# A change to a kernel

A Trainium2 kernel in raw Bass. Each change is traced through the code before it is run; then its result is given, and at the end why.

## The inputs

From the reference program:

~~~python
kernel_name = 'mk_cond_seq_d1_seqx_r4_af4df1'
~~~

The reference program's inputs, by name, type and shape:

~~~text
x: float32 [16, 256, 256]
cond_1024: float32 [16, 256]
L0_cond_ln_g: float32 [256]
L0_cond_ln_b: float32 [256]
L0_cond_Wg: float32 [256, 256]
L0_cond_bg: float32 [256]
L0_cond_Wb: float32 [256, 256]
L0_cond_bb: float32 [256]
L0_cond_Wqkv: float32 [768, 256]
L0_cond_bqkv: float32 [768]
L0_cond_Wp: float32 [256, 256]
L0_cond_bp: float32 [256]
L0_cond_W1: float32 [1024, 256]
L0_cond_b1: float32 [1024]
L0_cond_W2: float32 [256, 1024]
L0_cond_b2: float32 [256]
~~~

## The kernel

This version passes the check below. Parts that the changes do not touch are left out, as marked.

~~~python
from contextlib import ExitStack
import concourse.bass as bass
from concourse import mybir
F32 = mybir.dt.float32
F32R = mybir.dt.float32r
F16 = mybir.dt.float16
BF16 = mybir.dt.bfloat16
ALU = mybir.AluOpType
ACT = mybir.ActivationFunctionType
AX = mybir.AxisListType
P = 128
B, N, D, H = 16, 256, 256, 16
HD = D // H
KT = D // P
TT = N // P
HH = H // 2
EPS = 1e-5
MAX_ROW = P - 2
PART_ROW = (0, 4, 1, 5)
VC = 2 * HD
PV_SLOTS = (10, 2)
Q_SLOTS, K_SLOTS, V_SLOTS, P_SLOTS = (0, 1, 3, 4), (4, 5, 5, 6), (7, 7, 8, 8), (12, 13, 14, 15)
S_MT1, S_AH, S_MT0, S_XT = 1, 10, 9, 10
S_QH, S_KH, S_VH = 5, 7, 9
WARM = (10, 4, 4, 4)
V_FIRST = ((4, 5, 6, 6), (9, 10, 11, 12))
X_FIRST = 10
PIECE = 2
NSTK = 8
NX = 6
S_O1, S_O0 = 3, 12
def cond_block(nc, x, condT, vectors, WgT, WbT, WqkvT, WpT, bp, out):
    gb_dram = nc.dram_tensor("gb_rows", (B, 2 * D), F32, kind="Internal").ap()
    with ExitStack() as ctx:
        def sb(name, shape, dt=F32):
            return ctx.enter_context(nc.sbuf_tensor(name, shape, dt))
        def pb(name):
            return ctx.enter_context(nc.psum_tensor(name, [P, 512], F32))
        def sem(name):
            return ctx.enter_context(nc.semaphore(name))
        wqkv = sb("wqkv", [P, KT, 3 * D])
# ... lines 42 to 44 left out
        wp_h = sb("wp_h", [P, KT, D], F32R)
        wp_l = sb("wp_l", [P, KT, D], F32R)
        wg = sb("wg", [P, KT, D])
# ... lines 48 to 55 left out
        ident = sb("ident", [P, P])
# ... lines 57 to 80 left out
        m_l = sb("m_l", [HH * TT, 2, P], F32R)
        p32 = sb("p32", [P, H, KT * N])
        oT = sb("oT", [P, 2, 2 * N])
        rec = sb("rec", [P, TT, HH, 1])
        o_rows = sb("o_rows", [P, 2, N])
        o_sums, att = wg, wqkv[:, :, 0:D]
        aT_h = sb("aT_h", [P, KT, N], F32R)
        aT_l = sb("aT_l", [P, KT, N], F32R)
        gb = sb("gb", [P, 2, 2 * D])
# ... lines 90 to 95 left out
        sa_ps = [pb("sa0"), pb("sa1")]
        pv_ps = [pb("pv0"), pb("pv1")]
        m0, m1 = pb("m0"), pb("m1")
# ... lines 99 to 165 left out
        pv_done = sem("pv_done")
        oT_ready = sem("oT_ready")
        o_in = [sem("o_in0"), sem("o_in1")]
        rec_ready = sem("rec_ready")
        att_ready = sem("att_ready")
        aTh_ready = sem("aTh_ready")
        aTl_ready = sem("aTl_ready")
        proj_done = sem("proj_done")
        h1_ready = sem("h1_ready")
        pvt_done = sem("pvt_done")
        aT1_done = sem("aT1_done")
        aTth_ready = sem("aTth_ready")
        aTtl_ready = sem("aTtl_ready")
        oTt_ready = sem("oTt_ready")
        ot_done = sem("ot_done")
        rect_ready = sem("rect_ready")
# ... lines 182 to 189 left out
        def wait(eng, s, value):
            if value > 0:
                eng.wait_ge(s, value)
        def raw(ap):
            return ap.bitcast(F32)
        def has(a):
            return 0 <= a < B
        def first(a):
            return a == 0
        def half(a):
            return a // 2
        def par(a):
            return a % 2
        def max_sent(a, g):
            return 32 * (half(a) + (1 if g or par(a) else 0)) if a >= 0 else 0
        def xbuf(a):
            return xa[:, a % NX]
        def steps(body, first=-1, last=B - 1):
            for b in range(first, last):
                body(b)
# ... lines 210 to 213 left out
        def _(sp):
# ... lines 215 to 234 left out
                for n in (low, low + 2) if t == 0 else (2 * low, 2 * low + 1):
                    sp.dma_start(raw((qst, kst)[t][PART_ROW[n]:P:P // HD, p, g * HH:(g + 1) * HH, :]),
                                 raw(src)).then_inc(s, 16)
            def send_out(a, g):
                if not has(a):
                    return
                sp.wait_ge(oT_ready, 2 * a + g + 1)
                wait(sp, aTh_ready, 1 * a)
                wait(sp, aTl_ready, 1 * a)
                for n, dst in enumerate((o_rows, o_sums)):
                    sp.dma_start(dst[:, g, :], oT[n:P:2, g, :]).then_inc(o_in[g], 16)
            def stack(a, g):
                if not has(a):
                    return
                for t in range(2):
                    for low in range(2):
                        send(a, g, t, low)
            def step(b):
                if has(b - 1) or has(b) and not first(b):
                    stack(b + 1, 1)
                if has(b + 4) and has(b):
                    wait(sp, xn_ready, 1 * (b + 2) + 1)
                    wait(sp, h1_ready, 1 * (b - 2) + 1)
                    sp.dma_start(xbuf(b + 4), x_t[b + 4]).then_inc(x_in[(b + 4) % 4], 16)
                send_out(b - 1, 1)
                if has(b):
                    stack(b + 2, 0)
                if first(b + 1):
                    for t in range(2):
                        for low in range(2):
                            send(1, 1, t, low)
                if first(b + 1):
                    sp.wait_ge(gbrow_ready, 1)
                    sp.dma_start(gb_dram, gbrow[:]).then_inc(gb_out, 16)
                if has(b - 1):
                    wait(sp, y_ready, 1 * (b - 3) + 1)
                    if first(b - 1):
                        sp.wait_ge(gb_out, 16)
                    sp.dma_start(gb[:, par(b - 1)], gb_dram[b - 1].rearrange("(a n) -> a n", a=1)
                                 .broadcast_to([P, 2 * D])).then_inc(gb_in[par(b - 1)], 16)
                send_out(b, 0)
                if has(b - 2):
                    wait(sp, y_ready, 1 * (b - 2) + 1)
                    sp.dma_start(out_t[b - 2], y[:, par(b - 2)]).then_inc(y_out[par(b - 2)], 16)
# ... lines 279 to 298 left out
        def _(pool):
# ... lines 300 to 303 left out
            def maxima(a, g):
                if not has(a):
                    return
                wait(pool, ml_ready, 2 * a + g + 1)
                p = par(a)
                for r, m in ((0, m_h), (1, m_l)):
                    pool.dma_start(raw(qst[MAX_ROW + r:MAX_ROW + 1 + r, p, g * HH:(g + 1) * HH, :])
                                 .rearrange("a h (t n) -> a (h t) n", t=TT),
                                 raw(m[:, g, :])).then_inc(max_in[g][p], 16)
# ... lines 313 to 319 left out
            def add_bias(a):
                if first(a):
                    pool.wait_ge(bias_ready, 1)
                wait(pool, xn_ready, 1 * a + 1)
                pool.tensor_tensor(xbuf(a), xbuf(a),
                                   bias_b[:].rearrange("p (a n) -> p a n", a=1).broadcast_to([P, TT, D]),
                                   ALU.add).then_inc(xdb_ready, 1)
            def add_beta(a):
                wait(pool, gb_in[par(a)], 16 * (half(a) + 1))
                wait(pool, h1_ready, 1 * a + 1)
                wait(pool, y_ready, 1 * (a - 1) + 1)
                pool.tensor_tensor(h1b[:], h1[:], gb[:, par(a), D:2 * D].rearrange("p (a n) -> p a n", a=1)
                                   .broadcast_to([P, TT, D]), ALU.add).then_inc(h1b_ready, 1)
            def rstd_out(a):
                wait(pool, ln2_step, 4 * a + 3)
                wait(pool, y_ready, 1 * a)
                pool.tensor_tensor(rstd[:, 1], vare[:, 1], minus_half[:, 1], ALU.pow).then_inc(rstd_ready, 1)
            def low_h(a):
                if not has(a):
                    return
                wait(pool, hTh_ready, 1 * a + 1)
                pool.tensor_tensor(hT_l[:, par(a)], hT[:], hT_h[:, par(a)], ALU.subtract).then_inc(hTl_ready, 1)
            def low_att(a):
                wait(pool, aTh_ready, 1 * a + 1)
                pool.tensor_tensor(aT_l[:], o_rows[:], aT_h[:], ALU.subtract).then_inc(aTl_ready, 1)
            def low_full(a, t, ready):
                pool.wait_ge(full_ready, t + 1)
                pool.tensor_tensor(qk_l[:, par(a), t].rearrange("p g n -> p (g n)"), p32[:, H - 2 + t, :],
                                   qk_h[:, par(a), t].rearrange("p g n -> p (g n)"), ALU.subtract).then_inc(ready, 1)
            def step(b):
                for h in range(H):
                    if h == 5 and has(b):
                        one, two = has(b + 3), has(b - 2)
                        if one:
                            wait(pool, v_step, 3 * (b + 3) + 3)
                            wait(pool, xn_ready, 1 * (b + 3))
                        if two:
                            wait(pool, ln2_step, 4 * (b - 2) + 3)
                            wait(pool, y_ready, 1 * (b - 2))
                        which = slice(0 if one else 1, 2 if two else 1)
                        pool.tensor_tensor(rstd[:, which], vare[:, which], minus_half[:, which],
                                           ALU.pow).then_inc(rstd_ready, 1)
                    if first(b + 1) and h == 0:
                        low_full(1, 0, ql_ready)
                        rstd_x(2)
                        norm_x(2)
                    if first(b + 1) and h == 5:
                        low_full(1, 1, kl_ready)
                        pool.wait_ge(wph_ready, 1)
                        pool.tensor_tensor(wp_l[:], wp[:], wp_h[:], ALU.subtract).then_inc(wpl_ready, 1)
                    if h == 3:
                        maxima(b, 1)
                    if h == 10 and has(b - 1):
                        low_att(b - 1)
                    if h == 11 and has(b):
                        maxima(b + 1, 0)
                    if h == 6 and has(b - 2):
                        add_beta(b - 2)
                    if h == 5 and has(b + 3) and has(b):
                        norm_x(b + 3)
                    if h == 0 and has(b - 1):
                        add_bias(b - 1)
                    if h in (13, 14) and b == B - 2:
                        add_bias(b + h - 13)
                    if h == 12:
                        low_h(b + 3)
            def ones_k(p, first_h, last_h):
                for h in range(first_h, last_h, PIECE):
                    o = pool.memset(raw(kst[:, p, h:h + PIECE, :]).rearrange("p h n -> p (h n)"), 1.0)
                return o
# ... lines 390 to 410 left out
            steps(step)
            maxima(B - 1, 1)
            rstd_out(B - 3)
            add_beta(B - 3)
            low_att(B - 2)
            add_beta(B - 2)
            rstd_out(B - 2)
            wait(pool, gb_in[par(B - 1)], 16 * (half(B - 1) + 1))
# ... lines 419 to 423 left out
        def _(act):
# ... lines 425 to 430 left out
            def high_max(a, g, ps):
                wait(act, mT_done, 2 * a + g + 1)
                if a == 1 and g == 0:
                    act.wait_ge(max_first, 32)
                else:
                    wait(act, max_in[g][1 - par(a)], max_sent(a - 1, g))
                nc.scalar.activation(m_h[:, g, :], ps[0:HH * TT, 0:P], ACT.Copy, scale=-1.0).then_inc(mh_ready, 1)
# ... lines 438 to 455 left out
            def high_v(a, ps):
                wait(act, v_done, 1 * a + 1)
                wait(act, pv_done, 2 * (a - 1))
                nc.scalar.activation(v_st[:, par(a), :, :, 0:VC:2],
                                     ps[:].rearrange("p (t h d) -> p t h d", t=TT, h=H),
                                     ACT.Copy).then_inc(v_ready, 1)
            def evict_out(a, g):
                if not has(a):
                    return
                wait(act, pv_done, 2 * a + g + 1)
                wait(act, o_in[g], 32 * a)
                nc.scalar.activation(oT[:, g, :], pv_ps[g][:], ACT.Copy).then_inc(oT_ready, 1)
            def step(b):
                for h in range(H):
                    if h == S_O1:
                        evict_out(b - 1, 1)
# ... lines 472 to 484 left out
                            act.dma_start(raw(qst[MAX_ROW + r:MAX_ROW + 1 + r, 0, 0:HH, :])
                                          .rearrange("a h (t n) -> a (h t) n", t=TT),
                                          raw(m[:, 0, :])).then_inc(max_first, 16)
                    if h == S_AH and has(b - 1):
                        wait(act, att_ready, 2 * (b - 1) + 2)
                        wait(act, proj_done, 1 * (b - 2) + 1)
                        nc.scalar.activation(aT_h[:].rearrange("p k n -> p (k n)"),
                                             o_rows[:].rearrange("p k n -> p (k n)"), ACT.Copy).then_inc(aTh_ready, 1)
                    if h == S_VH and has(b + 1) and has(b - 1):
                        high_v(b + 1, m0)
                    if h == (X_FIRST if first(b + 1) else S_XT) + 1 and has(b + 3):
# ... lines 496 to 574 left out
                nc.scalar.activation(p32[:, h, :], last_st[h % 4][:], ACT.Exp).then_inc(exp_done, 1)
                if h == 1:
                    high_max(B - 1, 1, pv_ps[0])
            act.wait_ge(pvt_done, 1)
            wait(act, o_in[1], 32 * (B - 1))
            nc.scalar.activation(oT[:, 1, 0:N], pv_ps[1][:, 0:N], ACT.Copy).then_inc(oTt_ready, 1)
            act.wait_ge(pvt_done, 2)
            nc.scalar.activation(oT[:, 1, N:2 * N], m0[:, 0:N], ACT.Copy).then_inc(oTt_ready, 1)
            wait(act, att_ready, 2 * B - 1)
            wait(act, proj_done, B - 1)
            nc.scalar.activation(aT_h[:, 0, :], o_rows[:, 0, :], ACT.Copy).then_inc(aTth_ready, 1)
            act.wait_ge(aT1_done, 1)
            nc.scalar.activation(aT_h[:, 1, :], pv_ps[1][:, 0:N], ACT.Copy).then_inc(aTth_ready, 1)
        @block.vector
        def _(dve):
# ... lines 590 to 599 left out
            def low_max(a, g):
                if not has(a):
                    return
                wait(dve, mh_ready, 2 * a + g + 1)
                dve.scalar_tensor_tensor(out=m_l[:, g, :], in0=((pv_ps[1] if first(a) else m1), pv_ps[0])[g][0:HH * TT, 0:P], scalar=-1.0,
                                         in1=m_h[:, g, :], op0=ALU.mult, op1=ALU.subtract).then_inc(ml_ready, 1)
            def normalise(a, g, stage):
                if not has(a):
                    return
                if stage == 0:
                    wait(dve, o_in[g], 32 * (a + 1))
                    dve.reciprocal(o_sums[:, g, :], o_sums[:, g, :]).then_inc(rec_ready, 1)
                if stage == 1:
                    wait(dve, rec_ready, 2 * a + g + 1)
                    dve.tensor_tensor(o_rows[:, g, :], o_rows[:, g, :], o_sums[:, g, :],
                                      ALU.mult).then_inc(att_ready, 1)
            def low_qk(a, t, ps, hi_ready, lo_ready):
                if not has(a):
                    return
                wait(dve, hi_ready, 1 * a + 1)
                if t == 0:
                    wait(dve, stack_in[1][par(a)], 16 * NSTK * half(a))
                    wait(dve, stack_in[0][par(a)], 16 * NSTK * half(a))
                for g in range(KT):
                    o = dve.scalar_tensor_tensor(out=qk_l[:, par(a), t, g, :], in0=ps[:, g * N:(g + 1) * N],
                                                 scalar=vecs[:, 4 + t, g:g + 1], in1=qk_h[:, par(a), t, g, :],
                                                 op0=ALU.add, op1=ALU.subtract)
                o.then_inc(lo_ready, 1)
            def norm1(a, stage):
                if not has(a):
                    return
                if stage == 0:
                    wait(dve, x_in[a % 4], 16 * (a // 4 + 1))
                    for t in range(TT):
                        o = dve.bn_stats(stats[:, t, :], xbuf(a)[:, t, :])
                    o.then_inc(v_step, 1)
                if stage == 1:
                    wait(dve, v_step, 3 * a + 1)
                    wait(dve, xn_ready, 1 * a)
                    dve.memset(pause[:], 0.0)
                    for t in range(TT):
                        o = dve.bn_aggr(mv[:, t, :], stats[:, t, :])
                    o.then_inc(v_step, 1)
                if stage == 2:
                    wait(dve, v_step, 3 * a + 2)
                    dve.tensor_scalar(vare[:, 0], mv[:, :, 1], EPS, None, ALU.add).then_inc(v_step, 1)
                if stage == 3:
                    wait(dve, rstd_ready, 1 * a + 1)
                    wait(dve, xnT_done, 1 * a)
                    for t in range(TT):
                        o = dve.tensor_scalar(xn[:, t, :], xbuf(a)[:, t, :], mv[:, t, 0:1], rstd[:, 0, t:t + 1],
                                              ALU.subtract, ALU.mult)
                    o.then_inc(xn_ready, 1)
# ... lines 653 to 659 left out
            def low_h_direct(a):
                wait(dve, hTh_ready, 1 * a + 1)
                wait(dve, hT_ready, 1 * a + 1)
                dve.tensor_tensor(hT_l[:, par(a)], hT[:], hT_h[:, par(a)], ALU.subtract).then_inc(hTl_ready, 1)
            def residual(a, stage):
                if not has(a):
                    return
                if stage == 0:
                    wait(dve, proj_done, 1 * a + 1)
                    wait(dve, xdb_ready, 1 * a + 1)
                    wait(dve, h1b_ready, 1 * a)
                    dve.tensor_tensor(h1[:].rearrange("p t n -> p (t n)"), m1[:],
                                      xbuf(a).rearrange("p t n -> p (t n)"), ALU.add).then_inc(h1_ready, 1)
                if stage == 1:
                    wait(dve, h1_ready, 1 * a + 1)
                    for t in range(TT):
                        o = dve.bn_stats(stats2[:, t, :], h1[:, t, :])
                    o.then_inc(ln2_step, 1)
                if stage == 2:
                    wait(dve, ln2_step, 4 * a + 1)
                    dve.memset(pause[:], 0.0)
                    for t in range(TT):
                        o = dve.bn_aggr(mv2[:, t, :], stats2[:, t, :])
                    o.then_inc(ln2_step, 1)
                if stage == 3:
                    wait(dve, ln2_step, 4 * a + 2)
                    dve.tensor_scalar(vare[:, 1], mv2[:, :, 1], EPS, None, ALU.add).then_inc(ln2_step, 1)
                if stage == 4:
                    wait(dve, y_out[par(a)], 16 * half(a))
                    wait(dve, gb_in[par(a)], 16 * (half(a) + 1))
                    for t in range(TT):
                        o = dve.scalar_tensor_tensor(out=y[:, par(a), t, :], in0=h1[:, t, :], scalar=mv2[:, t, 0:1],
                                                     in1=gb[:, par(a), 0:D], op0=ALU.subtract, op1=ALU.mult)
                    o.then_inc(ln2_step, 1)
                if stage == 5:
                    wait(dve, ln2_step, 4 * a + 4)
                    wait(dve, rstd_ready, 1 * a + 6)
                    wait(dve, h1b_ready, 1 * a + 1)
                    for t in range(TT):
                        o = dve.scalar_tensor_tensor(out=y[:, par(a), t, :], in0=y[:, par(a), t, :],
                                                     scalar=rstd[:, 1, t:t + 1], in1=h1b[:, t, :],
                                                     op0=ALU.mult, op1=ALU.add)
                    o.then_inc(y_ready, 1)
            def last_out(a, g):
                wait(dve, pv_done, 2 * a + g + 1)
                wait(dve, o_in[g], 32 * a)
                dve.tensor_copy(oT[:, g, :], pv_ps[g][:]).then_inc(oT_ready, 1)
            def last_high_att(a):
                wait(dve, att_ready, 2 * a + 2)
                wait(dve, proj_done, 1 * (a - 1) + 1)
                dve.tensor_copy(aT_h[:], o_rows[:]).then_inc(aTh_ready, 1)
            def low_att_half(k):
                whole = (o_rows[:, 0, :], pv_ps[1][:, 0:N])[k]
                wait(dve, aTth_ready, k + 1)
                dve.tensor_tensor(aT_l[:, k, :], whole, aT_h[:, k, :], ALU.subtract).then_inc(aTtl_ready, 1)
            def normalise_half(c):
                sums = (sa_ps[0], pv_ps[0])[c][:, 0:N].rearrange("p (t h d) -> p t h d", t=TT, h=4)
                wait(dve, ot_done, c + 1)
                dve.reciprocal(rec[:, :, 4 * c:4 * c + 4], sums[:, :, :, 1:2]).then_inc(rect_ready, 1)
                wait(dve, rect_ready, c + 1)
                dve.tensor_tensor(att[:, :, P:2 * P].rearrange("p t (j d c) -> p c t j d", j=4, c=2)[:, c],
                                  sums[:, :, :, 0:VC:2], rec[:, :, 4 * c:4 * c + 4].broadcast_to([P, TT, 4, HD]),
                                  ALU.mult).then_inc(attt_ready, 1)
            def set_up_rows():
                dve.wait_ge(gbrow_done, 1)
                dve.tensor_copy(gbrow[:], pv_ps[0][0:B, :]).then_inc(gbrow_ready, 1)
            def step(b):
                between = {
                    (2, 1): [lambda: low_max(b, 1), lambda: normalise(b - 1, 0, 0)],
                    (3, 0): [lambda: residual(b - 2, 0), lambda: normalise(b - 1, 0, 1), lambda: residual(b - 2, 1)],
                    (4, 0): [lambda: residual(b - 2, 2)],
                    (4, 1): [lambda: residual(b - 2, 3)],
                    (5, 1): [lambda: low_qk(b + 2, 0, m0, qh_ready, ql_ready)],
                    (7, 0): [lambda: normalise(b - 1, 1, 0)],
                    (7, 1): [lambda: low_qk(b + 2, 1, m1, kh_ready, kl_ready)],
                    (8, 0): [lambda: normalise(b - 1, 1, 1)],
                    (9, 1): [lambda: residual(b - 2, 4)],
                    (12, 1): [lambda: norm1(b + 4, 0)],
                    (13, 1): [lambda: norm1(b + 4, 1)],
                    (14, 1): [lambda: norm1(b + 4, 2)],
                    (11, 0): [lambda: low_max(b + 1, 0), lambda: residual(b - 2, 5)],
                }
                if first(b):
                    between[(1, 1)] = between.pop((2, 1))
                if first(b + 1):
                    for slot in ((4, 0), (4, 1), (5, 1), (7, 1), (11, 0)):
                        del between[slot]
                    between[(9, 0)] = [lambda: low_max(0, 0)]
                for h in range(H):
                    for part in between.get((h, 0), []):
                        part()
                    maximum(b + 1, h)
                    for part in between.get((h, 1), []):
                        part()
# ... lines 754 to 795 left out
            steps(step)
            residual(B - 3, 0)
            low_max(B - 1, 1)
            for stage in (1, 2, 3):
                residual(B - 3, stage)
            normalise(B - 2, 0, 0)
            normalise(B - 2, 0, 1)
            last_out(B - 2, 1)
            residual(B - 3, 4)
            normalise(B - 2, 1, 0)
            normalise(B - 2, 1, 1)
            last_high_att(B - 2)
            last_out(B - 1, 0)
            residual(B - 3, 5)
            residual(B - 2, 0)
            for stage in (1, 2, 3):
                residual(B - 2, stage)
            normalise(B - 1, 0, 0)
            normalise(B - 1, 0, 1)
            normalise_half(0)
            normalise_half(1)
            low_att_half(0)
# ... lines 818 to 840 left out
        def _(pe):
            def mm(o, l, r, start, stop):
                return nc.tensor.matmul(o, l, r, start=start, stop=stop)
            def parts(o, l_h, l_l, r_h, r_l, k):
                for n, (l, r) in enumerate(((l_h, r_h), (l_l, r_h), (l_h, r_l))):
                    last = mm(o, l, r, k == 0 and n == 0, k == KT - 1 and n == 2)
                return last
# ... lines 848 to 858 left out
                          wqkv_l[:, k, 2 * D:3 * D], k)
                if quarter == 3:
                    o.then_inc(v_done, 1)
            def project_out(quarter):
                t, k = quarter // KT, quarter % KT
                o = parts(m1[:, t * D:(t + 1) * D], aT_h[:, k, t * P:(t + 1) * P],
                          aT_l[:, k, t * P:(t + 1) * P], wp_h[:, k, :], wp_l[:, k, :], k)
                if quarter == 3:
                    o.then_inc(proj_done, 1)
            def scores_max(a, h):
                if not has(a):
# ... lines 870 to 891 left out
            def weigh(b, g):
                p = par(b)
                wait(pe, exp_done, 16 * b + HH * (g + 1))
                wait(pe, oT_ready, 2 * b + g - 1)
                if g == 0:
                    wait(pe, v_ready, 1 * b + 1)
                    wait(pe, ml_ready, 2 * b + 2)
                if first(b):
                    pe.wait_ge((v_ones_ready, bias_ready)[g], 1)
                for q in range(2):
                    for k in range(TT):
                        for j in range(4):
                            h = HH * g + 4 * q + j
                            o = mm(pv_ps[g][32 * j:32 * j + VC, q * N:(q + 1) * N], v_st[:, p, k, h, :],
                                   p32[:, h, k * N:(k + 1) * N], k == 0, k == TT - 1)
                o.then_inc(pv_done, 1)
            def warm_up(n):
                for _ in range(n):
                    mm(sa_ps[1][:], zeros[:, 0:P], zeros[:], True, True)
            def transpose_max(a, g, ps):
# ... lines 912 to 961 left out
                            o = mm(m0[:, g * N:(g + 1) * N], l[:, k, g * P:(g + 1) * P], r[:, 1, k, :],
                                   n == 0 and g == 0 and k == 0, n == 2 and g == KT - 1 and k == KT - 1)
                o.then_inc(q_done, 1)
            def last_scores(h):
                b, p = B - 1, par(B - 1)
                if h % HH == 0:
                    wait(pe, max_in[h // HH][p], max_sent(b, h // HH))
                if h < 2:
                    wait(pe, exp_done, 16 * b + h - 1)
                elif h < 4:
                    wait(pe, max_done, 16 * b + H + h - 3)
                else:
                    wait(pe, exp_done, 16 * b + h - 3)
                for t in range(TT):
                    o = mm(last_st[h % 4][:, t * N:(t + 1) * N], kst[:, p, h, t * P:(t + 1) * P],
                           qst[:, p, h, :], True, True)
                o.then_inc(st_done, 1)
            def last_weigh(half):
                p, bank = par(B - 1), (pv_ps[1], m0)[half]
                wait(pe, exp_done, 16 * (B - 1) + 12 + 4 * half)
                if half == 0:
                    wait(pe, oT_ready, 2 * (B - 2) + 2)
                else:
                    wait(pe, v_ready, B)
                for k in range(TT):
                    for j in range(4):
                        h = HH + 4 * half + j
                        o = mm(bank[32 * j:32 * j + VC, 0:N], v_st[:, p, k, h, :],
                               p32[:, h, k * N:(k + 1) * N], k == 0, k == TT - 1)
                o.then_inc(pvt_done, 1)
            def last_project(quarters):
                for quarter in quarters:
                    if quarter == 0:
                        wait(pe, aTl_ready, B - 1)
                        wait(pe, h1_ready, B - 2)
                    project_out(quarter)
            def last_step():
                last_scores(0)
                last_scores(1)
# ... lines 1001 to 1004 left out
                weigh(B - 2, 1)
                for h in range(4, 8):
                    last_scores(h)
                for h in range(8, 11):
                    last_scores(h)
                last_scores(11)
                weigh(B - 1, 0)
                for h in range(12, 16):
                    last_scores(h)
                last_project((0, 1, 2, 3))
                last_weigh(0)
                last_weigh(1)
            def project_half(k, into):
                for t in range(TT):
# ... lines 1019 to 1024 left out
                if k == KT - 1 and into == 1:
                    o.then_inc(projb_done, 1)
            def finish():
                wait(pe, oT_ready, 2 * B - 1)
                for c, bank in ((0, sa_ps[0]), (1, pv_ps[0])):
                    pe.wait_ge(oTt_ready, c + 1)
                    for t in range(TT):
# ... lines 1032 to 1051 left out
            def step(b):
                for h in range(H):
# ... lines 1054 to 1093 left out
                    for quarter in [n for n in range(4) if P_SLOTS[n] == h and has(b - 1)]:
                        if quarter == 0 and first(b - 1):
                            pe.wait_ge(wpl_ready, 1)
                        if quarter == 0:
                            wait(pe, aTl_ready, 1 * (b - 1) + 1)
                            wait(pe, h1_ready, 1 * (b - 2) + 1)
                            wait(pe, kl_ready, (1 * (b + 2) + 1) if has(b + 2) else B)
                            wait(pe, ml_ready, 2 * min(b + 1, B - 1) + 1)
                        project_out(quarter)
                    if h < 4 and first(b + 1):
                        if h == 0:
                            pe.wait_ge(kl_ready, 1)
# ... lines 1106 to 1140 left out
def kernel(**inputs):
# ... lines 1142 to 1151 left out
    def by_rows(w):
        return np.moveaxis(w.reshape((2, 2, HH // 2, HD) + w.shape[1:]), 1, 3).reshape(w.shape)
# ... lines 1154 to 1165 left out
    args = [nc.dram_tensor(name, a.shape, mybir.dt.from_np(a.dtype), kind="ExternalInput").ap()
            for name, a in arrays.items()]
    args.append(nc.dram_tensor("out_dram", (B, N, D), F32, kind="ExternalOutput").ap())
# ... lines 1169 to 1172 left out
~~~

## The check

Each version is built for the chip and then run in the instruction-level simulator with its race detector on. The run must end, and the outputs must be finite and agree with the reference within bounds. A version can fail by a data race, a semaphore race, a deadlock, NaN or inf, wrong values, a read of memory that it has not written, or a refusal by the build. The simulator fills memory that was never written with NaN and refuses most reads of bytes that still belong to an earlier tile.

## Change 1, to the kernel above

~~~diff
--- before.py
+++ after.py
@@ -20,7 +20,9 @@
 VC = 2 * HD
 PV_SLOTS = (10, 2)
 Q_SLOTS, K_SLOTS, V_SLOTS, P_SLOTS = (0, 1, 3, 4), (4, 5, 5, 6), (7, 7, 8, 8), (12, 13, 14, 15)
-S_MT1, S_AH, S_MT0, S_XT = 1, 10, 9, 10
+S_MT1, S_MT0, S_XT = 1, 9, 10
+OUT_PRODUCTS = [(l, r, k, t) for k in range(2) for l, r in ((0, 0), (0, 1), (1, 0)) for t in range(2)]
+S_AH, S_LA = (12, 13), 9
 S_QH, S_KH, S_VH = 5, 7, 9
 WARM = (10, 4, 4, 4)
 V_FIRST = ((4, 5, 6, 6), (9, 10, 11, 12))
@@ -30,6 +32,7 @@
 NX = 6
 S_O1, S_O0 = 3, 12
 def cond_block(nc, x, condT, vectors, WgT, WbT, WqkvT, WpT, bp, out):
+    rec_dram = nc.dram_tensor("rec_rows", (2, HH // 2, 2 * N), F32, kind="Internal").ap()
     gb_dram = nc.dram_tensor("gb_rows", (B, 2 * D), F32, kind="Internal").ap()
     with ExitStack() as ctx:
         def sb(name, shape, dt=F32):
@@ -81,9 +84,10 @@
         m_l = sb("m_l", [HH * TT, 2, P], F32R)
         p32 = sb("p32", [P, H, KT * N])
         oT = sb("oT", [P, 2, 2 * N])
-        rec = sb("rec", [P, TT, HH, 1])
+        rec = sb("rec", [P, 2, TT, HH, 1])
         o_rows = sb("o_rows", [P, 2, N])
-        o_sums, att = wg, wqkv[:, :, 0:D]
+        sums = sb("sums", [P, 2, HH * N // P])
+        o_rec, att = wg, wqkv[:, :, 0:D]
         aT_h = sb("aT_h", [P, KT, N], F32R)
         aT_l = sb("aT_l", [P, KT, N], F32R)
         gb = sb("gb", [P, 2, 2 * D])
@@ -166,13 +170,19 @@
         pv_done = sem("pv_done")
         oT_ready = sem("oT_ready")
         o_in = [sem("o_in0"), sem("o_in1")]
+        sums_in = [sem("sums_in0"), sem("sums_in1")]
+        rec_out = [sem("rec_out0"), sem("rec_out1")]
+        rec_in = [sem("rec_in0"), sem("rec_in1")]
+        o_done = sem("o_done")
         rec_ready = sem("rec_ready")
         att_ready = sem("att_ready")
+        attT_done = sem("attT_done")
         aTh_ready = sem("aTh_ready")
         aTl_ready = sem("aTl_ready")
         proj_done = sem("proj_done")
         h1_ready = sem("h1_ready")
         pvt_done = sem("pvt_done")
+        aT0_done = sem("aT0_done")
         aT1_done = sem("aT1_done")
         aTth_ready = sem("aTth_ready")
         aTtl_ready = sem("aTtl_ready")
@@ -235,20 +245,37 @@
                 for n in (low, low + 2) if t == 0 else (2 * low, 2 * low + 1):
                     sp.dma_start(raw((qst, kst)[t][PART_ROW[n]:P:P // HD, p, g * HH:(g + 1) * HH, :]),
                                  raw(src)).then_inc(s, 16)
+            def by_transfer(a, g):
+                return has(a) and 2 * a + g < 2 * B - 3
             def send_out(a, g):
-                if not has(a):
+                if not by_transfer(a, g):
                     return
                 sp.wait_ge(oT_ready, 2 * a + g + 1)
-                wait(sp, aTh_ready, 1 * a)
-                wait(sp, aTl_ready, 1 * a)
-                for n, dst in enumerate((o_rows, o_sums)):
-                    sp.dma_start(dst[:, g, :], oT[n:P:2, g, :]).then_inc(o_in[g], 16)
+                wait(sp, rec_out[g], 16 * a)
+                sp.dma_start(sums[:, g, :], oT[1:P:32, g, :]).then_inc(sums_in[g], 16)
+                wait(sp, aTh_ready, 2 * (a - 1) + g + 1)
+                wait(sp, aTl_ready, 2 * (a - 1) + g + 1)
+                sp.dma_start(o_rows[:, g, :], oT[0:P:2, g, :].rearrange("(j d) n -> d j n", j=4)).then_inc(o_in[g], 16)
+            def store_rec(a, g):
+                if not by_transfer(a, g):
+                    return
+                sp.wait_ge(rec_ready, 2 * a + g + 1)
+                sp.dma_start(rec_dram[g], sums[:, g, :]).then_inc(rec_out[g], 16)
+            def spread_rec(a, g):
+                if not by_transfer(a, g):
+                    return
+                sp.wait_ge(rec_out[g], 16 * (a + 1))
+                wait(sp, att_ready, 2 * (a - 1) + g + 1)
+                sp.dma_start(o_rec[:, g, :], rec_dram[g].rearrange("j (d n) -> d (j n)", d=1)
+                             .broadcast_to([HD, 4 * 2 * N])).then_inc(rec_in[g], 16)
             def stack(a, g):
                 if not has(a):
                     return
                 for t in range(2):
                     for low in range(2):
                         send(a, g, t, low)
+                        if g == 0 and t == 0 and low == 0:
+                            spread_rec(a - 3, 1)
             def step(b):
                 if has(b - 1) or has(b) and not first(b):
                     stack(b + 1, 1)
@@ -257,8 +284,13 @@
                     wait(sp, h1_ready, 1 * (b - 2) + 1)
                     sp.dma_start(xbuf(b + 4), x_t[b + 4]).then_inc(x_in[(b + 4) % 4], 16)
                 send_out(b - 1, 1)
+                store_rec(b - 1, 0)
+                store_rec(b - 1, 1)
+                spread_rec(b - 1, 0)
                 if has(b):
                     stack(b + 2, 0)
+                if not has(b + 2):
+                    spread_rec(b - 1, 1)
                 if first(b + 1):
                     for t in range(2):
                         for low in range(2):
@@ -339,9 +371,10 @@
                     return
                 wait(pool, hTh_ready, 1 * a + 1)
                 pool.tensor_tensor(hT_l[:, par(a)], hT[:], hT_h[:, par(a)], ALU.subtract).then_inc(hTl_ready, 1)
-            def low_att(a):
-                wait(pool, aTh_ready, 1 * a + 1)
-                pool.tensor_tensor(aT_l[:], o_rows[:], aT_h[:], ALU.subtract).then_inc(aTl_ready, 1)
+            def low_att(a, g):
+                wait(pool, aTh_ready, 2 * a + g + 1)
+                pool.tensor_tensor(aT_l[:, g, :], o_rows[:, g, :], aT_h[:, g, :],
+                                   ALU.subtract).then_inc(aTl_ready, 1)
             def low_full(a, t, ready):
                 pool.wait_ge(full_ready, t + 1)
                 pool.tensor_tensor(qk_l[:, par(a), t].rearrange("p g n -> p (g n)"), p32[:, H - 2 + t, :],
@@ -369,10 +402,10 @@
                         pool.tensor_tensor(wp_l[:], wp[:], wp_h[:], ALU.subtract).then_inc(wpl_ready, 1)
                     if h == 3:
                         maxima(b, 1)
-                    if h == 10 and has(b - 1):
-                        low_att(b - 1)
                     if h == 11 and has(b):
                         maxima(b + 1, 0)
+                    if h == 11 and has(b - 1):
+                        low_att(b - 1, 0)
                     if h == 6 and has(b - 2):
                         add_beta(b - 2)
                     if h == 5 and has(b + 3) and has(b):
@@ -383,6 +416,8 @@
                         add_bias(b + h - 13)
                     if h == 12:
                         low_h(b + 3)
+                    if h == 13 and has(b - 1):
+                        low_att(b - 1, 1)
             def ones_k(p, first_h, last_h):
                 for h in range(first_h, last_h, PIECE):
                     o = pool.memset(raw(kst[:, p, h:h + PIECE, :]).rearrange("p h n -> p (h n)"), 1.0)
@@ -411,8 +446,8 @@
             steps(step)
             maxima(B - 1, 1)
             rstd_out(B - 3)
+            low_att(B - 2, 0)
             add_beta(B - 3)
-            low_att(B - 2)
             add_beta(B - 2)
             rstd_out(B - 2)
             wait(pool, gb_in[par(B - 1)], 16 * (half(B - 1) + 1))
@@ -463,8 +498,13 @@
                 if not has(a):
                     return
                 wait(act, pv_done, 2 * a + g + 1)
-                wait(act, o_in[g], 32 * a)
+                wait(act, sums_in[g], 16 * a)
+                wait(act, o_in[g], 16 * a)
                 nc.scalar.activation(oT[:, g, :], pv_ps[g][:], ACT.Copy).then_inc(oT_ready, 1)
+            def high_att(a, g):
+                wait(act, att_ready, 2 * a + g + 1)
+                wait(act, proj_done, 1 * (a - 1) + 1)
+                nc.scalar.activation(aT_h[:, g, :], o_rows[:, g, :], ACT.Copy).then_inc(aTh_ready, 1)
             def step(b):
                 for h in range(H):
                     if h == S_O1:
@@ -485,11 +525,9 @@
                             act.dma_start(raw(qst[MAX_ROW + r:MAX_ROW + 1 + r, 0, 0:HH, :])
                                           .rearrange("a h (t n) -> a (h t) n", t=TT),
                                           raw(m[:, 0, :])).then_inc(max_first, 16)
-                    if h == S_AH and has(b - 1):
-                        wait(act, att_ready, 2 * (b - 1) + 2)
-                        wait(act, proj_done, 1 * (b - 2) + 1)
-                        nc.scalar.activation(aT_h[:].rearrange("p k n -> p (k n)"),
-                                             o_rows[:].rearrange("p k n -> p (k n)"), ACT.Copy).then_inc(aTh_ready, 1)
+                    for g in range(2):
+                        if h == S_AH[g] and has(b - 1):
+                            high_att(b - 1, g)
                     if h == S_VH and has(b + 1) and has(b - 1):
                         high_v(b + 1, m0)
                     if h == (X_FIRST if first(b + 1) else S_XT) + 1 and has(b + 3):
@@ -575,14 +613,16 @@
                 nc.scalar.activation(p32[:, h, :], last_st[h % 4][:], ACT.Exp).then_inc(exp_done, 1)
                 if h == 1:
                     high_max(B - 1, 1, pv_ps[0])
+                if h == S_LA:
+                    high_att(B - 2, 0)
             act.wait_ge(pvt_done, 1)
-            wait(act, o_in[1], 32 * (B - 1))
+            act.wait_ge(o_done, 1)
             nc.scalar.activation(oT[:, 1, 0:N], pv_ps[1][:, 0:N], ACT.Copy).then_inc(oTt_ready, 1)
             act.wait_ge(pvt_done, 2)
             nc.scalar.activation(oT[:, 1, N:2 * N], m0[:, 0:N], ACT.Copy).then_inc(oTt_ready, 1)
-            wait(act, att_ready, 2 * B - 1)
+            act.wait_ge(aT0_done, 1)
             wait(act, proj_done, B - 1)
-            nc.scalar.activation(aT_h[:, 0, :], o_rows[:, 0, :], ACT.Copy).then_inc(aTth_ready, 1)
+            nc.scalar.activation(aT_h[:, 0, :], sa_ps[1][:, 0:N], ACT.Copy).then_inc(aTth_ready, 1)
             act.wait_ge(aT1_done, 1)
             nc.scalar.activation(aT_h[:, 1, :], pv_ps[1][:, 0:N], ACT.Copy).then_inc(aTth_ready, 1)
         @block.vector
@@ -603,16 +643,29 @@
                 wait(dve, mh_ready, 2 * a + g + 1)
                 dve.scalar_tensor_tensor(out=m_l[:, g, :], in0=((pv_ps[1] if first(a) else m1), pv_ps[0])[g][0:HH * TT, 0:P], scalar=-1.0,
                                          in1=m_h[:, g, :], op0=ALU.mult, op1=ALU.subtract).then_inc(ml_ready, 1)
-            def normalise(a, g, stage):
-                if not has(a):
-                    return
-                if stage == 0:
-                    wait(dve, o_in[g], 32 * (a + 1))
-                    dve.reciprocal(o_sums[:, g, :], o_sums[:, g, :]).then_inc(rec_ready, 1)
-                if stage == 1:
-                    wait(dve, rec_ready, 2 * a + g + 1)
-                    dve.tensor_tensor(o_rows[:, g, :], o_rows[:, g, :], o_sums[:, g, :],
-                                      ALU.mult).then_inc(att_ready, 1)
+            def reciprocal(a, g):
+                if not has(a):
+                    return
+                wait(dve, sums_in[g], 16 * (a + 1))
+                dve.reciprocal(sums[:, g, :], sums[:, g, :]).then_inc(rec_ready, 1)
+            def normalise(a, g):
+                if not has(a):
+                    return
+                wait(dve, o_in[g], 16 * (a + 1))
+                wait(dve, rec_in[g], 16 * (a + 1))
+                dve.tensor_tensor(o_rows[:, g, :], o_rows[:, g, :], o_rec[:, g, :], ALU.mult).then_inc(att_ready, 1)
+            def by_rows(t, g):
+                return att[:, t, g * P:(g + 1) * P].rearrange("p (j d c) -> p c j d", j=HH // 2, c=2)
+            def normalise_tokens(a, g):
+                by_head = pv_ps[g][:].rearrange("p (t h d) -> p t h d", t=TT, h=HH)
+                wait(dve, o_done, 2 * (a - B + 2) + g)
+                dve.reciprocal(rec[:, g], by_head[:, :, :, 1:2]).then_inc(rec_ready, 1)
+                wait(dve, rec_ready, 2 * a + g + 1)
+                for t in range(TT):
+                    o = dve.tensor_tensor(by_rows(t, g), by_head[:, t, :, 0:VC:2].rearrange("p (c j) d -> p c j d", c=2),
+                                          rec[:, g, t].rearrange("p (c j) d -> p c j d", c=2)
+                                          .broadcast_to([P, 2, HH // 2, HD]), ALU.mult)
+                o.then_inc(att_ready, 1)
             def low_qk(a, t, ps, hi_ready, lo_ready):
                 if not has(a):
                     return
@@ -661,6 +714,9 @@
                 wait(dve, hTh_ready, 1 * a + 1)
                 wait(dve, hT_ready, 1 * a + 1)
                 dve.tensor_tensor(hT_l[:, par(a)], hT[:], hT_h[:, par(a)], ALU.subtract).then_inc(hTl_ready, 1)
+            def low_att(a):
+                wait(dve, aTh_ready, 2 * a + 2)
+                dve.tensor_tensor(aT_l[:, 1, :], pv_ps[1][:, 0:N], aT_h[:, 1, :], ALU.subtract).then_inc(aTl_ready, 1)
             def residual(a, stage):
                 if not has(a):
                     return
@@ -702,37 +758,39 @@
                     o.then_inc(y_ready, 1)
             def last_out(a, g):
                 wait(dve, pv_done, 2 * a + g + 1)
-                wait(dve, o_in[g], 32 * a)
+                wait(dve, sums_in[g], 16 * (a if g else B - 1))
+                wait(dve, o_in[g], 16 * (a if g else B - 1))
                 dve.tensor_copy(oT[:, g, :], pv_ps[g][:]).then_inc(oT_ready, 1)
             def last_high_att(a):
-                wait(dve, att_ready, 2 * a + 2)
-                wait(dve, proj_done, 1 * (a - 1) + 1)
-                dve.tensor_copy(aT_h[:], o_rows[:]).then_inc(aTh_ready, 1)
+                dve.wait_ge(attT_done, 1)
+                wait(dve, aTh_ready, 2 * a + 1)
+                dve.tensor_copy(aT_h[:, 1, :], pv_ps[1][:, 0:N]).then_inc(aTh_ready, 1)
             def low_att_half(k):
-                whole = (o_rows[:, 0, :], pv_ps[1][:, 0:N])[k]
+                bank = (sa_ps[1], pv_ps[1])[k]
                 wait(dve, aTth_ready, k + 1)
-                dve.tensor_tensor(aT_l[:, k, :], whole, aT_h[:, k, :], ALU.subtract).then_inc(aTtl_ready, 1)
+                dve.tensor_tensor(aT_l[:, k, :], bank[:, 0:N], aT_h[:, k, :], ALU.subtract).then_inc(aTtl_ready, 1)
             def normalise_half(c):
-                sums = (sa_ps[0], pv_ps[0])[c][:, 0:N].rearrange("p (t h d) -> p t h d", t=TT, h=4)
+                by_head = (sa_ps[0], pv_ps[0])[c][:, 0:N].rearrange("p (t h d) -> p t h d", t=TT, h=4)
                 wait(dve, ot_done, c + 1)
-                dve.reciprocal(rec[:, :, 4 * c:4 * c + 4], sums[:, :, :, 1:2]).then_inc(rect_ready, 1)
+                dve.reciprocal(rec[:, 1, :, 4 * c:4 * c + 4], by_head[:, :, :, 1:2]).then_inc(rect_ready, 1)
                 wait(dve, rect_ready, c + 1)
                 dve.tensor_tensor(att[:, :, P:2 * P].rearrange("p t (j d c) -> p c t j d", j=4, c=2)[:, c],
-                                  sums[:, :, :, 0:VC:2], rec[:, :, 4 * c:4 * c + 4].broadcast_to([P, TT, 4, HD]),
+                                  by_head[:, :, :, 0:VC:2], rec[:, 1, :, 4 * c:4 * c + 4].broadcast_to([P, TT, 4, HD]),
                                   ALU.mult).then_inc(attt_ready, 1)
             def set_up_rows():
                 dve.wait_ge(gbrow_done, 1)
                 dve.tensor_copy(gbrow[:], pv_ps[0][0:B, :]).then_inc(gbrow_ready, 1)
             def step(b):
                 between = {
-                    (2, 1): [lambda: low_max(b, 1), lambda: normalise(b - 1, 0, 0)],
-                    (3, 0): [lambda: residual(b - 2, 0), lambda: normalise(b - 1, 0, 1), lambda: residual(b - 2, 1)],
+                    (2, 1): [lambda: low_max(b, 1), lambda: reciprocal(b - 1, 0)],
+                    (3, 0): [lambda: residual(b - 2, 0), lambda: residual(b - 2, 1)],
                     (4, 0): [lambda: residual(b - 2, 2)],
                     (4, 1): [lambda: residual(b - 2, 3)],
                     (5, 1): [lambda: low_qk(b + 2, 0, m0, qh_ready, ql_ready)],
-                    (7, 0): [lambda: normalise(b - 1, 1, 0)],
+                    (7, 0): [lambda: reciprocal(b - 1, 1)],
                     (7, 1): [lambda: low_qk(b + 2, 1, m1, kh_ready, kl_ready)],
-                    (8, 0): [lambda: normalise(b - 1, 1, 1)],
+                    (10, 1): [lambda: normalise(b - 1, 0)],
+                    (11, 1): [lambda: normalise(b - 1, 1)],
                     (9, 1): [lambda: residual(b - 2, 4)],
                     (12, 1): [lambda: norm1(b + 4, 0)],
                     (13, 1): [lambda: norm1(b + 4, 1)],
@@ -796,22 +854,21 @@
             steps(step)
             residual(B - 3, 0)
             low_max(B - 1, 1)
+            reciprocal(B - 2, 0)
             for stage in (1, 2, 3):
                 residual(B - 3, stage)
-            normalise(B - 2, 0, 0)
-            normalise(B - 2, 0, 1)
             last_out(B - 2, 1)
+            normalise(B - 2, 0)
+            normalise_tokens(B - 2, 1)
+            last_high_att(B - 2)
+            low_att(B - 2)
             residual(B - 3, 4)
-            normalise(B - 2, 1, 0)
-            normalise(B - 2, 1, 1)
-            last_high_att(B - 2)
             last_out(B - 1, 0)
             residual(B - 3, 5)
             residual(B - 2, 0)
+            normalise_tokens(B - 1, 0)
             for stage in (1, 2, 3):
                 residual(B - 2, stage)
-            normalise(B - 1, 0, 0)
-            normalise(B - 1, 0, 1)
             normalise_half(0)
             normalise_half(1)
             low_att_half(0)
@@ -859,10 +916,14 @@
                           wqkv_l[:, k, 2 * D:3 * D], k)
                 if quarter == 3:
                     o.then_inc(v_done, 1)
-            def project_out(quarter):
-                t, k = quarter // KT, quarter % KT
-                o = parts(m1[:, t * D:(t + 1) * D], aT_h[:, k, t * P:(t + 1) * P],
-                          aT_l[:, k, t * P:(t + 1) * P], wp_h[:, k, :], wp_l[:, k, :], k)
+            def project_out(a, quarter):
+                for l, r, k, t in OUT_PRODUCTS[3 * quarter:3 * quarter + 3]:
+                    if (l, r, t) == (0, 0, 0):
+                        wait(pe, aTh_ready, 2 * a + k + 1)
+                    if (l, t) == (1, 0):
+                        wait(pe, aTl_ready, 2 * a + k + 1)
+                    o = mm(m1[:, t * D:(t + 1) * D], (aT_h, aT_l)[l][:, k, t * P:(t + 1) * P], (wp_h, wp_l)[r][:, k, :],
+                           (l, r, k, t) == OUT_PRODUCTS[0], (l, r, k, t) == OUT_PRODUCTS[-1])
                 if quarter == 3:
                     o.then_inc(proj_done, 1)
             def scores_max(a, h):
@@ -905,6 +966,13 @@
                             o = mm(pv_ps[g][32 * j:32 * j + VC, q * N:(q + 1) * N], v_st[:, p, k, h, :],
                                    p32[:, h, k * N:(k + 1) * N], k == 0, k == TT - 1)
                 o.then_inc(pv_done, 1)
+            def out_by_token(a, g):
+                wait(pe, oT_ready, 2 * a + g + 1)
+                for t in range(TT):
+                    for c in range(2):
+                        o = nc.tensor.transpose(pv_ps[g][:, t * N + c * P:t * N + (c + 1) * P],
+                                                oT[:, g, c * N + t * P:c * N + (t + 1) * P], ident[:])
+                o.then_inc(o_done, 1)
             def warm_up(n):
                 for _ in range(n):
                     mm(sa_ps[1][:], zeros[:, 0:P], zeros[:], True, True)
@@ -962,6 +1030,11 @@
                             o = mm(m0[:, g * N:(g + 1) * N], l[:, k, g * P:(g + 1) * P], r[:, 1, k, :],
                                    n == 0 and g == 0 and k == 0, n == 2 and g == KT - 1 and k == KT - 1)
                 o.then_inc(q_done, 1)
+            def turn_att(a):
+                wait(pe, att_ready, 2 * a + 2)
+                for t in range(TT):
+                    o = nc.tensor.transpose(pv_ps[1][:, t * P:(t + 1) * P], att[:, t, P:2 * P], ident[:])
+                o.then_inc(attT_done, 1)
             def last_scores(h):
                 b, p = B - 1, par(B - 1)
                 if h % HH == 0:
@@ -980,7 +1053,7 @@
                 p, bank = par(B - 1), (pv_ps[1], m0)[half]
                 wait(pe, exp_done, 16 * (B - 1) + 12 + 4 * half)
                 if half == 0:
-                    wait(pe, oT_ready, 2 * (B - 2) + 2)
+                    wait(pe, aTl_ready, 2 * (B - 1))
                 else:
                     wait(pe, v_ready, B)
                 for k in range(TT):
@@ -992,9 +1065,8 @@
             def last_project(quarters):
                 for quarter in quarters:
                     if quarter == 0:
-                        wait(pe, aTl_ready, B - 1)
                         wait(pe, h1_ready, B - 2)
-                    project_out(quarter)
+                    project_out(B - 2, quarter)
             def last_step():
                 last_scores(0)
                 last_scores(1)
@@ -1005,13 +1077,16 @@
                 weigh(B - 2, 1)
                 for h in range(4, 8):
                     last_scores(h)
+                out_by_token(B - 2, 1)
                 for h in range(8, 11):
                     last_scores(h)
+                turn_att(B - 2)
                 last_scores(11)
                 weigh(B - 1, 0)
                 for h in range(12, 16):
                     last_scores(h)
                 last_project((0, 1, 2, 3))
+                out_by_token(B - 1, 0)
                 last_weigh(0)
                 last_weigh(1)
             def project_half(k, into):
@@ -1025,7 +1100,10 @@
                 if k == KT - 1 and into == 1:
                     o.then_inc(projb_done, 1)
             def finish():
-                wait(pe, oT_ready, 2 * B - 1)
+                wait(pe, att_ready, 2 * B - 1)
+                for t in range(TT):
+                    o = nc.tensor.transpose(sa_ps[1][:, t * P:(t + 1) * P], att[:, t, 0:P], ident[:])
+                o.then_inc(aT0_done, 1)
                 for c, bank in ((0, sa_ps[0]), (1, pv_ps[0])):
                     pe.wait_ge(oTt_ready, c + 1)
                     for t in range(TT):
@@ -1095,11 +1173,10 @@
                         if quarter == 0 and first(b - 1):
                             pe.wait_ge(wpl_ready, 1)
                         if quarter == 0:
-                            wait(pe, aTl_ready, 1 * (b - 1) + 1)
                             wait(pe, h1_ready, 1 * (b - 2) + 1)
                             wait(pe, kl_ready, (1 * (b + 2) + 1) if has(b + 2) else B)
                             wait(pe, ml_ready, 2 * min(b + 1, B - 1) + 1)
-                        project_out(quarter)
+                        project_out(b - 1, quarter)
                     if h < 4 and first(b + 1):
                         if h == 0:
                             pe.wait_ge(kl_ready, 1)
~~~

### Trace

1. Diff, in order.
- Constants: `OUT_PRODUCTS` (12 products, k outermost), `S_AH = (12, 13)`, `S_LA = 9`.
- DRAM `rec_dram` is (2, 4, 512). `rec` is doubled, `sums` is [128, 2, 16], and `o_rec` takes over `wg`.
- New semaphores: `sums_in`, `rec_out`, `rec_in`, `o_done`, `attT_done`, `aT0_done`.
- SP: `send_out` is split into sums and values, with `store_rec` and `spread_rec` added.
- Pool: `low_att(a, g)` in halves at h = 11 and 13. The tail has `low_att(B-2, 0)` only.
- ACT: `evict_out` waits, `high_att` halves, `S_LA` in the tail, `aT_h` half 0 from `sa_ps[1]`.
- DVE: `reciprocal`, new `normalise`, `normalise_tokens`, `low_att(B-2)` for half 1, reordered tail.
- PE: new `project_out`, `out_by_token`, `turn_att`, a changed wait in `last_weigh`, new transposes in `finish`.

2. Is the sums path well shaped? `oT[1:P:32, g, :]` is 4 × 512 = 2048 elements, and `sums[:, g, :]` is 128 × 16 = 2048. `rec_dram[g]` is 4 × 512. `sums` adds 128 bytes per partition and `rec` another 64, so growth is small.

3. Can `rec_dram[g]` be overwritten while `spread_rec(a-1, g)` still reads it? `store_rec(a, g)` waits `rec_ready >= 2a+g+1`. DVE issues `reciprocal(a, g)` after `normalise(a-1, g)`, which waits `rec_in[g] >= 16*a`. That full count closes it. `o_rec` is guarded by `wait(sp, att_ready, 2 * (a - 1) + g + 1)`, and `sums` by `wait(sp, rec_out[g], 16 * a)`. `oT` is guarded by both waits in `evict_out`.

4. Does SP block for ever? At b = 1, `store_rec(0, 0)` needs DVE slot (2, 1) and `store_rec(0, 1)` needs slot (7, 0). `spread_rec(0, 1)` comes inside `stack(3, 0)` after its first send, which needs low q from slot (5, 1). `normalise` sits at (10, 1) and (11, 1), later than all of these. At b = 14, `not has(16)` gives `spread_rec(13, 1)`. For a = 14 only g = 0 transfers (28 < 29). Its store belongs to a step(15) whose call is left out; the old code likewise sent `send_out(B-1, 0)` from a step beyond 14. No cycle shows.

5. Does `project_out` accumulate properly? Product 0 is (0,0,0,0) with start. It clears the written bits of the whole `m1` bank, so t = 1 without start overwrites its own columns. The Trainium skill's PSUM page gives this for disjoint columns of one bank. The last product is (1,0,1,1). `aT_h` is waited for at 2a+k+1 before (0,0,k,0), and `aT_l` before (1,0,k,0).

6. Do the values land in the rows that `wp` expects? Before, `oT[0:P:2]`, [64, 512], filled 128 × 256 in flat order, so partition = j*32 + d*2 + q. The host's `by_rows` is [g, j, d, q], the same order, and is unchanged. Now `"(j d) n -> d j n"` gives flat d*2048 + j*512 + n, hence partition = d*8 + j*2 + q. For j = 0, d = 1, q = 0 that is row 8 where the weight is at row 2. `spread_rec` uses the same d-major order, so the normalisation agrees with itself but the projection does not. The DVE `by_rows` for the tail is still (j d c). The source also steps partitions in its second dimension, which the Trainium skill's DMA page says mis-addresses on the chip. Under either reading the finite result differs: a value fault in batches 0 to 14.

7. Which shared counters get increments from two engines in the tail? `rec_ready` and `att_ready` are DVE only. `oT_ready`: ACT makes 29 in `evict_out(14, 0)` and DVE makes 30 in `last_out(14, 1)`. `reciprocal(B-2, 0)` stands before it and waits `sums_in[0] >= 240`, whose DMA waited `oT_ready >= 29`. Ordered.

8. `aTh_ready`: ACT makes 29 in `high_att(14, 0)`. DVE makes 30 in `last_high_att`, after `wait(dve, aTh_ready, 2 * a + 1)`, that is 29. Ordered.

9. `aTl_ready`: Pool has made 28 by the end of batch 13. Then Pool's `low_att(14, 0)` waits only `aTh_ready >= 29` and increments. DVE's `low_att(14)` waits `aTh_ready >= 30` and increments too. Is the second ordered behind the first? DVE before it runs `last_out(14,1)`, `normalise(14,0)`, `normalise_tokens(14,1)` and `last_high_att`. Their waits are on `pv_done`, `sums_in[1]`, `o_in`, `rec_in[0]`, `o_done`, `rec_ready`, `attT_done` and `aTh_ready`. None comes from Pool's subtract.
- `attT_done` comes from PE's `turn_att(14)`, placed before `last_project`, so PE has not yet waited for 29 there.
- Pool may still be at `rstd_out(B - 3)`, which precedes its `low_att`. `rstd_out` needs only `residual(13, 3)`, which DVE has passed.

10. Who reads that count? PE's `last_project` runs `project_out(14, 1)`, where product (1,0,0,0) waits `aTl_ready >= 2*14+0+1 = 29`. From 28, either Pool's or DVE's increment reaches 29. If DVE's comes first, PE reads `aT_l[:, 0, :]` with Pool's write unordered. The wait for 30 comes only at (1,0,1,0), after those reads. The old code had Pool alone incrementing here and waited for `B - 1` once. Could DVE's increment also meet the earlier wait for 28? `high_att(14, 0)` waits `proj_done >= 14`, which follows that wait, so no. The fault is at 29 and does not depend on timing: nothing orders the two increments.

11. Remaining places.
- `turn_att` overwrites `pv_ps[1]` after `att_ready >= 30`, when DVE has read it. `last_weigh(0)` reuses the bank after `aTl_ready >= 30`; both increments are needed for that, so it holds.
- `out_by_token(15, 0)` waits `oT_ready >= 31`.
- `finish` waits `att_ready >= 31` before reusing `sa_ps[1]`; its exp readers are covered by `last_weigh(1)`.
- The DVE reciprocal and product each take one PSUM input; transposes write fp32 PSUM from fp32 SBUF.
- Lines 1001 to 1004 of `last_step` are left out; they stand before `weigh(B - 2, 1)`, and the printed order gives them no wait on Pool's later subtract.

12. Two faults remain. The row order gives wrong values, seen only when outputs are compared. The unordered Pool and DVE increments of `aTl_ready`, with PE waiting for 29, are met during the run by the race detector. The forecast is a semaphore race first, with wrong values behind it.

Verdict before the run: it fails with a semaphore race (chance of passing: 4 in 100).

### Result

The version was refused by the build.

~~~text
AssertionError: Cannot rearrange SBTensorHandle or PSumTensorHandle across different partitions
  line 319, in _: steps(step, last=B)
  line 219, in steps: body(b)
  line 307, in step: send_out(b, 0)
  line 258, in send_out: sp.dma_start(o_rows[:, g, :], oT[0:P:2, g, :].rearrange("(j d) n -> d j n", j=4)).then_inc(o_in[g], 16)
~~~

## Trying a fix

Step 6 found this line. Bass refuses `rearrange("(j d) n -> d j n", j=4)` because it splits oT's partitions. Plain `oT[0:P:2, g, :]` and a j-major reciprocal broadcast restore `wp`'s row order; a `wait_ge` for Pool's increment closes steps 9 and 10's separate race.

~~~diff
--- before.py
+++ after.py
@@ -256,5 +256,5 @@
                 wait(sp, aTh_ready, 2 * (a - 1) + g + 1)
                 wait(sp, aTl_ready, 2 * (a - 1) + g + 1)
-                sp.dma_start(o_rows[:, g, :], oT[0:P:2, g, :].rearrange("(j d) n -> d j n", j=4)).then_inc(o_in[g], 16)
+                sp.dma_start(o_rows[:, g, :], oT[0:P:2, g, :]).then_inc(o_in[g], 16)
             def store_rec(a, g):
                 if not by_transfer(a, g):
@@ -267,6 +267,6 @@
                 sp.wait_ge(rec_out[g], 16 * (a + 1))
                 wait(sp, att_ready, 2 * (a - 1) + g + 1)
-                sp.dma_start(o_rec[:, g, :], rec_dram[g].rearrange("j (d n) -> d (j n)", d=1)
-                             .broadcast_to([HD, 4 * 2 * N])).then_inc(rec_in[g], 16)
+                sp.dma_start(o_rec[:, g, :], rec_dram[g].rearrange("j (d n) -> j d n", d=1)
+                             .broadcast_to([HH // 2, HD, 2 * N])).then_inc(rec_in[g], 16)
             def stack(a, g):
                 if not has(a):
@@ -717,4 +717,5 @@
             def low_att(a):
                 wait(dve, aTh_ready, 2 * a + 2)
+                wait(dve, aTl_ready, 2 * a + 1)
                 dve.tensor_tensor(aT_l[:, 1, :], pv_ps[1][:, 0:N], aT_h[:, 1, :], ALU.subtract).then_inc(aTl_ready, 1)
             def residual(a, stage):
~~~

Both transfers now fill row 32j + 2d + q, matching `by_rows` on the host and in the tail, and no partition is regrouped. The added wait orders DVE's thirtieth increment after Pool's twenty-ninth; Pool's half needs only DVE work already issued, so no cycle is expected. The risk is the broadcast of 4 by 16 by 512 elements into 128 by 256, not yet built, and bank uses in left-out tail lines. A pass is likelier than not. Chance of passing: 66 in 100.

The patched version was refused by the build.

~~~text
ValueError: Unable to balance aps with more than 3 dims for APs wg and rec_rows with shapes [128, 1, 1, 256] and [4, 16, 2, 256]; aps [[512, 128], [1, 1], [1, 1], [1, 256]] and [[512, 4], [0, 16], [256, 2], [1, 256]]
  line 319, in _: steps(step, last=B)
  line 219, in steps: body(b)
  line 289, in step: spread_rec(b - 1, 0)
  line 269, in spread_rec: sp.dma_start(o_rec[:, g, :], rec_dram[g].rearrange("j (d n) -> j d n", d=1)
~~~

### A second try, on top of the first

The first refusal is gone: the build now passes `send_out` and stops in `spread_rec`, where the first patch fell short. The message pairs `wg`, the storage of `o_rec`, with `rec_rows`. The destination has 128 partitions of 256 elements. The source has `j` with step 512 and count 4, the broadcast with step 0 and count 16, then `q` with step 256 and count 2, then 256 tokens. Both total 32768 elements, but one walk over `j`, `d`, `q` and tokens needs four dims, and balancing allows three. The row order is right, so a repair has to keep it and drop a dim. One transfer per `j` leaves 16, 2 and 256, the split that the `o_rows` load already has inside its 64, 2 and 256. Four transfers add 64 to `rec_in[g]`, so `normalise` must count 64 per batch.

~~~diff
--- before.py
+++ after.py
@@ -267,6 +267,7 @@
                 sp.wait_ge(rec_out[g], 16 * (a + 1))
                 wait(sp, att_ready, 2 * (a - 1) + g + 1)
-                sp.dma_start(o_rec[:, g, :], rec_dram[g].rearrange("j (d n) -> j d n", d=1)
-                             .broadcast_to([HH // 2, HD, 2 * N])).then_inc(rec_in[g], 16)
+                for j in range(HH // 2):
+                    sp.dma_start(o_rec[j * VC:(j + 1) * VC, g, :], rec_dram[g, j].rearrange("(d n) -> d n", d=1)
+                                 .broadcast_to([HD, 2 * N])).then_inc(rec_in[g], 16)
             def stack(a, g):
                 if not has(a):
@@ -653,5 +654,5 @@
                     return
                 wait(dve, o_in[g], 16 * (a + 1))
-                wait(dve, rec_in[g], 16 * (a + 1))
+                wait(dve, rec_in[g], 64 * (a + 1))
                 dve.tensor_tensor(o_rows[:, g, :], o_rows[:, g, :], o_rec[:, g, :], ALU.mult).then_inc(att_ready, 1)
             def by_rows(t, g):
~~~

Each transfer writes 32 partitions of 256 from a 512-element row repeated 16 times, so three dims suffice and row 32j + 2d + q is kept. The wait for 64 per batch counts all four transfers, and the next batch's transfers follow `att_ready`, hence that wait; the last count is 960. The run proper has not been reached, so the tail's bank reuse in left-out lines and the slot order remain the risk. A pass is somewhat likelier than not. Chance of passing: 68 in 100.

The patched version passed the check.

The pass confirms that the build accepts the plain `oT` view and the four broadcasts, and that the values agree; it was not run on a chip. The patch cures the fault for the check. One broadcast of four rows, two heads in each, becomes four transfers. No run tested the `aTl_ready` wait alone; it holds DVE's subtraction until Pool's has completed. The first forecast's "needs only DVE work already issued" is false: Pool's half waits for ACT's `high_att(14, 0)`.

## Why change 1 failed

The deciding rule comes from the first message: a view of an `SBTensorHandle` or `PSumTensorHandle`, as `oT` is here, may not be rearranged across its partitions. Before the change `send_out` used plain slices, `oT[n:P:2, g, :]`, and no reciprocal passed through DRAM.

The second refusal gives a rule for the first repair: a transfer is not balanced if one of its sides, once its last run is split to match the other side's, needs more than three dims.

No chip is involved, since the build stopped both times.

On a chip. The build refuses this version, so no program exists and nothing reaches a chip.

The trace in hindsight. Step 6 went wrong. It saw that the source "steps partitions in its second dimension", and assumed that the view would build and yield finite wrong values. It did not ask whether the builder accepts such a rearrange on an SBUF tensor.

The Trainium skill's DMA page says of a like view, `(k p) f -> p k f`, that it builds and runs; the message disagrees for this one. The printed code showed the operand plainly: `oT` comes from `sb`, and the grouped dimension is its partitions.

Step 6's arithmetic holds: row 8d + 2j + q against 32j + 2d + q. Step 4 left the call of step(15) open; the message shows `steps(step, last=B)`, which includes it. Its claim that the first send of `stack(3, 0)` needs low q rests on left-out lines of `send`; that call passes `low` as 0.

Step 12 and the verdict were wrong as well: they forecast a semaphore race met during a run, but the build stopped first. No run reached the race of steps 9 and 10, so none confirms it. By the printed code it holds, since DVE's increment is ordered neither after PE's wait for 29 nor after Pool's increment. The patched version does not have it: `wait(dve, aTl_ready, 2 * a + 1)` orders DVE's increment after Pool's.

To carry over. When a change adds a `rearrange` to a view of an SBUF or PSUM tensor, check first whether it splits the partition dimension and moves a part of it, since this builder refused such a view here. Only then compute where the rows would land, do any reordering on the DRAM side or with separate transfers, and for a DMA count the dims that each side of the transfer needs once its last run is split to match the other side's.
